# Transformer block: causal attention, layer norms and gated feed-forward over eight batches

A Trainium2 kernel in raw Bass, and a series of changes to it. Each change is traced through the code, then its result is given.

The kernel runs causal attention with 16 heads over `B` = 8 batches of 512 tokens, in four head groups per batch, then a residual sum, a normalisation, a SiLU-gated feed-forward layer and a second normalisation. The sync queue moves inputs, the high and low parts of Q and K, and the negated row maxima; TensorE does the transposes and products, ScalarE the PSUM copies and exponentials, VectorE the maxima and divisions, and GpSimd the masks and the splitting of maxima. Projections, weight transposes and scores share the two PSUM pairs `st_ps`, which TensorE and ScalarE take in turn through their own `next_pair` counters, while maxima rotate through the three banks `mx_ps`. Maxima run `LAG` = 2 groups ahead of the scores that subtract them. Each engine runs its own program, and counting semaphores order every handover.

## The inputs

The reference program's inputs, by name, type and shape:

~~~text
L0_attn_x: float32 [8, 512, 128]
L0_attn_w_qkv: float32 [128, 384]
L0_ffn_w_gate: int32 [384, 128]
L0_ffn_w_up: int32 [384, 128]
L0_ffn_w_down: int32 [128, 384]
~~~

## The kernel

This version passes the check below.

~~~python
from contextlib import ExitStack
import concourse.bass as bass
from concourse import mybir
F32 = mybir.dt.float32
F32R = mybir.dt.float32r
BF16 = mybir.dt.bfloat16
I32 = mybir.dt.int32
ALU = mybir.AluOpType
ACT = mybir.ActivationFunctionType
AX = mybir.AxisListType
P = 128
B, T, C = 8, 512, 128
H, D = 16, 8
HID = 384
NB = T // P
HG = 4
NG = H // HG
GROUPS = B * NG
SLOTS = 5
UNITS = 2 * SLOTS
TERMS = 4
KD = TERMS * D
KM = KD + 1
KS = KD + 3
MX = 10
LAG = 2
VW = 32
MASKED = -3.0e38
SM_SCALE = 1.0 / float(D) ** 0.5
W_SCALE = 1.0 / 127.0
EPS = 1e-5
HC = HID // P
SCR = 16 * 4
LOADED = 16 * 4
NM_LOADED = 16 * 2
def key_block_place(hh, j):
    return ((hh, 0), (HG + hh, 0), (2 * HG + hh % 2, 256 * (hh // 2)), (HG + hh, 384))[j]
def max_blocks(k):
    if k < HG:
        return [(k, 3, 0)]
    if k < 2 * HG:
        return [(k - HG, 2, 0), (k - HG, 0, 384)]
    return [(k - 2 * HG, 1, 0), (k - 2 * HG + 2, 1, 256)]
MX_PLACE = (0, 1, 2, 3, 6, 7, 8, 9, 10, 11)
NM_PLACE = 4
OT_PLACE = 5
def attention_ffn(nc, x, w_qkv, w_gate, w_up, w_down, out):
    ctx = ExitStack()
    with ctx:
        def sb(name, shape, dt):
            return ctx.enter_context(nc.sbuf_tensor(name, shape, dt))
        def sem(name):
            return ctx.enter_context(nc.semaphore(name))
        psum = ctx.enter_context(nc.psum_tensor("psum", [P, 8, 512], F32))
        st_ps = [psum[:, 0:2, :], psum[:, 2:4, :]]
        mx_ps = [psum[:, 4, :], psum[:, 5, :], psum[:, 6, :]]
        pv_ps = psum[:, 7, :]
        identf = sb("identf", [P, P], F32)
        tri_f = sb("tri_f", [P, 4, P], F32)
        tri = sb("tri", [P, 4, P], BF16)
        wqkv = sb("wqkv", [P, 3 * C], F32)
        wraw = sb("wraw", [P, 3, HID], I32)
        wdeq = sb("wdeq", [P, 3, HID], F32)
        wT = sb("wT", [P, 3, HID], F32)
        xa = [sb(f"xa{u}", [P, NB, C], F32) for u in range(2)]
        xT = sb("xT", [P, T], F32)
        res = sb("res", [P, B * NB, C], F32)
        parts = sb("parts", [P, 2, 2, T], F32)
        qx = [sb(f"qx{u}", [P, 2 * NG, T], F32) for u in range(2)]
        kx = [sb(f"kx{u}", [P, 2 * NG, T], F32) for u in range(2)]
        vx = [sb(f"vx{u}", [P, NB * H * VW + VW // 2], F32) for u in range(2)]
        nm = [sb(f"nm{u}", [P, HG, 8], F32) for u in range(2)]
        nm_parts = sb("nm_parts", [P, P], F32)
        nm_T = [sb(f"nm_T{u}", [2 * HG * NB, P], F32) for u in range(2)]
        pt = [sb(f"pt{u}", [P, UNITS, 512], F32) for u in range(2)]
        oT = sb("oT", [P, T], F32)
        rsum = sb("rsum", [P, 2 * NB * HG], F32)
        attn = sb("attn", [P, NB, C], F32)
        scr_q = [nc.dram_tensor(f"scr_q{u}", (H * D, TERMS, T), F32, kind="Internal").ap() for u in range(2)]
        scr_k = [nc.dram_tensor(f"scr_k{u}", (H * D, TERMS, T), F32, kind="Internal").ap() for u in range(2)]
        stats = sb("stats", [P, 2, NB, 6], F32)
        mv = sb("mv", [P, 2, NB, 2], F32)
        veps = sb("veps", [P, 2, NB], F32)
        rstd = sb("rstd", [P, 2, NB], F32)
        minus_half = sb("minus_half", [P, NB], F32)
        x1 = [sb(f"x1_{u}", [P, NB, C], F32) for u in range(2)]
        x1T = [sb(f"x1T{u}", [P, T], F32) for u in range(2)]
        sg = [sb(f"sg{u}", [P, T], F32) for u in range(2)]
        hid = sb("hid", [P, HC, T], F32)
        r2 = sb("r2", [P, NB, C], F32)
        yo = [sb(f"yo{u}", [P, NB, C], F32) for u in range(2)]
        x_in = [sem(f"x_in{u}") for u in range(2)]
        res_in = sem("res_in")
        w_in = sem("w_in")
        wff_in = sem("wff_in")
        ident_made = sem("ident_made")
        tri_step = sem("tri_step")
        tri_made = sem("tri_made")
        rows_set = sem("rows_set")
        v_zeroed = sem("v_zeroed")
        v_ones = sem("v_ones")
        small_set = sem("small_set")
        pool_gate = sem("pool_gate")
        dve_gate = sem("dve_gate")
        xt_made = sem("xt_made")
        xt_copied = sem("xt_copied")
        q_made = sem("q_made")
        k_made = sem("k_made")
        v_made = sem("v_made")
        v_copied = sem("v_copied")
        hi_made = sem("hi_made")
        lo_made = sem("lo_made")
        scr_written = sem("scr_written")
        qk_loaded = [[sem(f"qk_loaded{u}{g}") for g in range(NG)] for u in range(2)]
        mx_full = sem("mx_full")
        mx_reduced = sem("mx_reduced")
        nm_made = sem("nm_made")
        nm_hi = sem("nm_hi")
        nm_split = sem("nm_split")
        nm_turned = sem("nm_turned")
        nm_copied = sem("nm_copied")
        nm_loaded = sem("nm_loaded")
        st_full = sem("st_full")
        exp_done = sem("exp_done")
        diag_done = sem("diag_done")
        pv_done = sem("pv_done")
        ot_copied = sem("ot_copied")
        o_turned = sem("o_turned")
        rs_made = sem("rs_made")
        attn_made = sem("attn_made")
        res_made = sem("res_made")
        out_stored = [sem(f"out_stored{u}") for u in range(2)]
        wff_deq = sem("wff_deq")
        wff_turned = sem("wff_turned")
        wff_copied = sem("wff_copied")
        st1_made = sem("st1_made")
        mv1_made = sem("mv1_made")
        ve1_made = sem("ve1_made")
        rstd1_made = sem("rstd1_made")
        x1_made = sem("x1_made")
        x1_turned = sem("x1_turned")
        x1t_copied = sem("x1t_copied")
        gate_full = sem("gate_full")
        up_full = sem("up_full")
        silu_done = sem("silu_done")
        hid_made = sem("hid_made")
        y_full = sem("y_full")
        r2_made = sem("r2_made")
        st2_made = sem("st2_made")
        mv2_made = sem("mv2_made")
        ve2_made = sem("ve2_made")
        rstd2_made = sem("rstd2_made")
        yo_made = sem("yo_made")
        x_v = x.rearrange("b (n p) c -> b p n c", p=P)
        out_v = out.rearrange("b (n p) c -> b p n c", p=P)
        def bodies(eng, body):
            with eng.Fori(0, (B - 2) // 2) as i:
                for u in range(2):
                    body(i, u, True, True)
            body((B - 2) // 2, 0, False, True)
            body((B - 2) // 2, 1, False, False)
        def fills(i, u, n):
            return i + (u + n // NG) // 2 + 1, (u + n // NG) % 2
        def whole_batches(eng, step):
            step(0, 0, True, False)
            with eng.Fori(0, (B - 4) // 2) as i:
                step(2 * i + 1, 1, False, False)
                step(2 * i + 2, 0, False, False)
            step(B - 3, 1, False, False)
            step(B - 2, 0, False, False)
            step(B - 1, 1, False, True)
        block = ctx.enter_context(nc.Block())
        @block.sync
        def _(sp):
            def x_of(b):
                return x_v[bass.ds(b, 1)].rearrange("a p n c -> (a p) n c")
            def write_parts(b, u):
                for n, scr in enumerate((scr_q[u], scr_k[u])):
                    for part, made in enumerate((hi_made, lo_made)):
                        sp.wait_ge(made, 2 * b + n + 1)
                        terms = (scr[:, 2 * part:2 * part + 2, :], scr[:, part::2, :])[n]
                        sp.dma_start(terms, parts[:, n, part, :].unsqueeze(1).to_broadcast([P, 2, T])).then_inc(scr_written, 16)
            def read_rows(b, u, g):
                half, par = g // 2, g % 2
                sp.wait_ge(scr_written, SCR * b + SCR)
                for dst, scr in ((qx[u], scr_q[u]), (kx[u], scr_k[u])):
                    src = scr.rearrange("(a e y d) r t -> a y (d r) e t", a=2, e=2, y=4, d=D)
                    for f in range(2):
                        sp.dma_start(dst[64 * f:64 * f + KD, 2 * g:2 * g + 2, :],
                                     src[half, 2 * f + par]).then_inc(qk_loaded[u][g], 16)
            def load_negmax(m, u, g):
                sp.wait_ge(nm_copied, m + 1)
                for f in range(2):
                    sp.dma_start(qx[u][64 * f + KM:64 * f + KS, 2 * g:2 * g + 2, :]
                                 .rearrange("r e (i q) -> r (e i) q", q=P),
                                 nm_T[g % 2][16 * f:16 * f + 16, :]).then_inc(nm_loaded, 16)
            for u in range(2):
                sp.sem_inc(out_stored[u], 16)
            sp.dma_start(xa[0][:], x_of(0)).then_inc(x_in[0], 16)
            sp.dma_start(wqkv[:], w_qkv).then_inc(w_in, 16)
            sp.dma_start(xa[1][:], x_of(1)).then_inc(x_in[1], 16)
            for n, w in enumerate((w_gate, w_up)):
                sp.dma_start(wraw[:, n, :].rearrange("p (c d) -> p c d", c=HC),
                             w.rearrange("(c p) d -> p c d", p=P)).then_inc(wff_in, 16)
            sp.dma_start(wraw[:, 2, :], w_down).then_inc(wff_in, 16)
            write_parts(0, 0)
            sp.wait_ge(rows_set, 2)
            for g in range(NG):
                read_rows(0, 0, g)
            load_negmax(0, 0, 0)
            load_negmax(1, 0, 1)
            write_parts(1, 1)
            sp.wait_ge(rows_set, 4)
            for g in range(2):
                read_rows(1, 1, g)
            def body(i, u, prep, more):
                b = 2 * i + u
                for n in range(NG):
                    if more or n + 2 < NG:
                        load_negmax(NG * b + n + 2, fills(i, u, n + 2)[1], (n + 2) % NG)
                    if n == 0:
                        if prep:
                            sp.wait_ge(xt_made, b + 1)
                            sp.dma_start(xa[u][:], x_of(b + 2)).then_inc(x_in[u], 16)
                        sp.dma_start(res[:, bass.ds(NB * b, NB), :], x_of(b)).then_inc(res_in, 16)
                        if more:
                            for g in (2, 3):
                                sp.wait_ge(st_full, SLOTS * NG * b)
                                read_rows(b + 1, 1 - u, g)
                    if n == 2 and prep:
                        for g in range(NG):
                            sp.wait_ge(qk_loaded[u][g], LOADED * fills(i, u, 0)[0])
                        write_parts(b + 2, u)
                    if n == 3 and prep:
                        sp.wait_ge(st_full, SLOTS * NG * b + SLOTS * 2)
                        for g in range(2):
                            read_rows(b + 2, u, g)
            bodies(sp, body)
            with sp.Fori(0, B // 2) as i:
                for u in range(2):
                    sp.wait_ge(yo_made, NB * 2 * i + NB * (u + 1))
                    sp.dma_start(out_v[bass.ds(2 * i + u, 1)].rearrange("a p n c -> (a p) n c"),
                                 yo[u][:]).then_inc(out_stored[u], 16)
            for u in range(2):
                sp.wait_ge(out_stored[u], 16 + 16 * (B // 2))
        @block.tensor
        def _(pe):
            turn = [0]
            def next_pair():
                turn[0] += 1
                return st_ps[(turn[0] - 1) % 2]
            def transposes4(dst, src):
                for n in range(NB):
                    last = pe.transpose(dst[:, P * n:P * n + P], src[:, P * n:P * n + P], identf[:])
                return last
            def turn_x(b, i, u, dst):
                pe.wait_ge(x_in[u], 16 * i + 16)
                transposes4(dst, xa[u][:].rearrange("p n c -> p (n c)")).then_inc(xt_made, 1)
            def project_qk(b, pair):
                pe.wait_ge(xt_copied, b + 1)
                for n in range(2):
                    pe.matmul(pair[:, n, :], wqkv[:, C * n:C * n + C], xT[:],
                              start=True, stop=True).then_inc((q_made, k_made)[n], 1)
            def project_v(b, dst):
                pe.wait_ge(xt_copied, b + 1)
                for n in range(NB):
                    last = pe.matmul(dst[:, C * n:C * n + C], xT[:, P * n:P * n + P], wqkv[:, 2 * C:3 * C],
                                     start=True, stop=True)
                last.then_inc(v_made, 1)
            def turn_negmax(m):
                pe.wait_ge(nm_split, m + 1)
                pe.transpose(mx_ps[NM_PLACE % 3][:, 0:P], nm_parts[:], identf[:]).then_inc(nm_turned, 1)
            def turn_out(hf):
                pe.wait_ge(ot_copied, hf + 2)
                transposes4(mx_ps[OT_PLACE % 3], oT[:]).then_inc(o_turned, 1)
            def scores(u, g, s):
                pair = next_pair()
                for bank in (2 * s, 2 * s + 1):
                    blocks = [(hh, j) for hh in range(HG) for j in range(NB) if key_block_place(hh, j)[0] == bank]
                    for n, (hh, j) in enumerate(blocks):
                        col, width, at = key_block_place(hh, j)[1], T - P * j, 64 * (hh % 2)
                        last = pe.matmul(pair[:, bank % 2, col:col + width],
                                         kx[u][at:at + KS, 2 * g + hh // 2, P * j:P * j + P].bitcast(F32R),
                                         qx[u][at:at + KS, 2 * g + hh // 2, P * j:T].bitcast(F32R),
                                         start=(n == 0), stop=(n == len(blocks) - 1), skip_group_check=True)
                last.then_inc(st_full, 1)
            def maxima(u, g, k):
                bank, at = mx_ps[MX_PLACE[k] % 3], 64 * (k % 2)
                blocks = max_blocks(k)
                for n, (hh, i, col) in enumerate(blocks):
                    width = P * (i + 1)
                    pe.matmul(bank[:, col:col + width],
                              qx[u][at:at + KM, 2 * g + hh // 2, P * i:P * i + P].bitcast(F32R),
                              kx[u][at:at + KM, 2 * g + hh // 2, 0:width].bitcast(F32R),
                              start=(n == 0), stop=False, skip_group_check=True)
                diag = [(col + P * i) // P for _, i, col in blocks]
                diagonal = bank.rearrange("p (m c) -> p m c", c=P)[:, diag[0]:NB:max(1, diag[-1] - diag[0]), :]
                for part in range(2):
                    dst = diagonal[:, :, 64 * part:64 * part + 64]
                    mask = tri[at:at + 64, 2 + part, 0:64 * len(diag)].rearrange("p (m c) -> p m c", c=64)
                    last = pe.matmul(dst, tri[at:at + 64, part, :], mask, start=False, stop=(part == 1),
                                     skip_group_check=True)
                last.then_inc(mx_full, 1)
            def values(G, u, g, j):
                half, par = g // 2, g % 2
                pe.wait_ge(diag_done, NB * G + (1, 2, 4, 3)[j])
                for hh in range(HG):
                    bank, col = key_block_place(hh, j)
                    at = (j * H + 8 * half + 2 * hh + par) * VW + (VW // 2) * (1 - par)
                    last = pe.matmul(pv_ps[VW * hh:VW * hh + VW, P * j:T], vx[u][:, at:at + VW],
                                     pt[g % 2][:, bank, col:col + T - P * j], start=(j == 0 and par == 0),
                                     stop=(j == NB - 1 and par == 1), skip_group_check=True)
                if j == NB - 1:
                    last.then_inc(pv_done, 1)
            def group(G, S=None, M=None, NM=None, PV=None, X=None, OT=None):
                for s in range(SLOTS):
                    if S is not None:
                        u, g, freed = S
                        if s == 0:
                            pe.wait_ge(nm_loaded, NM_LOADED * G + NM_LOADED)
                            for sem_, value in freed:
                                pe.wait_ge(sem_, value)
                        elif s == SLOTS - 1 and X is not None:
                            pe.wait_ge(exp_done, SLOTS * G + SLOTS - 1)
                        elif not (isinstance(G, int) and G == 0 and s == 1):
                            pe.wait_ge(exp_done, SLOTS * G + s - 1)
                        else:
                            pe.wait_ge(wff_copied, 3)
                        scores(u, g, s)
                    if M is not None:
                        m, um, gm, filled = M
                        if s == 0:
                            pe.wait_ge(qk_loaded[um][gm], LOADED * filled)
                        for k in (2 * s, 2 * s + 1):
                            if not (isinstance(m, int) and m == 0 and k < 3):
                                if k == 5 and NM is not None:
                                    pe.wait_ge(nm_copied, NM + 1)
                                elif k == 6 and OT is not None:
                                    pe.wait_ge(attn_made, OT + 2)
                                elif k != 5:
                                    pe.wait_ge(mx_reduced, MX * m + (-2, -1, 0, 1, 4, 0, 3, 5, 6, 7)[k])
                            maxima(um, gm, k)
                    if s == 1 and NM is not None:
                        pe.wait_ge(mx_reduced, MX * M[0] + 2 if M is not None else MX * GROUPS)
                        turn_negmax(NM)
                    if s == 2 and OT is not None:
                        pe.wait_ge(mx_reduced, MX * M[0] + 3 if M is not None else MX * GROUPS)
                        turn_out(OT)
                    if PV is not None and s in (1, 2, 4):
                        b, u, n = PV
                        if s == 1:
                            pe.wait_ge(exp_done, SLOTS * (G - 1) + SLOTS)
                            if n == 0:
                                pe.wait_ge(v_copied, b + 1)
                            if n % 2 == 0:
                                pe.wait_ge(ot_copied, 2 * b + n // 2 + 1)
                        for j in {1: (0,), 2: (1,), 4: (2, 3)}[s]:
                            values(G - 1, u, n, j)
                    if s == 3 and X is not None:
                        pe.wait_ge(exp_done, SLOTS * G + 3)
                        X(next_pair())
            pe.wait_ge(ident_made, 1)
            pair = next_pair()
            turn_x(0, 0, 0, pair[:, 0, :])
            pe.wait_ge(w_in, 16)
            project_qk(0, next_pair())
            pair = next_pair()
            project_v(0, pair[:, 0, :])
            turn_x(1, 0, 1, pair[:, 1, :])
            pe.wait_ge(rows_set, 2)
            pe.wait_ge(tri_made, 4)
            group(-2, M=(0, 0, 0, 1))
            pe.wait_ge(wff_deq, 3)
            pe.wait_ge(lo_made, 2)
            pair = next_pair()
            for n in range(3):
                if n == 2:
                    pe.wait_ge(v_copied, 1)
                    pe.wait_ge(xt_copied, 2)
                    pair = next_pair()
                for c in range(HC):
                    last = pe.transpose(pair[:, n % 2, P * c:P * c + P], wdeq[:, n, P * c:P * c + P], identf[:])
                last.then_inc(wff_turned, 1)
            group(-1, M=(1, 0, 1, 1), NM=0)
            def take_qk(pair):
                project_qk(1, pair)
            group(0, S=(0, 0, [(wff_copied, 2)]), M=(2, 0, 2, 1), NM=1, X=take_qk)
            pe.wait_ge(rows_set, 4)
            def body(i, u, prep, more):
                b = 2 * i + u
                def take_v_x(pair):
                    project_v(b + 1, pair[:, 0, :])
                    if prep:
                        turn_x(b + 2, i + 1, u, pair[:, 1, :])
                for n in range(NG):
                    G = NG * b + n + 1
                    S = M = X = None
                    if more or n + 1 < NG:
                        freed = [(exp_done, SLOTS * G - 1)]
                        if n == 0 and more:
                            freed = freed + [(lo_made, 2 * b + 4)]
                        if n == 1 and more:
                            freed = [(v_copied, b + 2)] + ([(xt_copied, b + 3)] if prep else [])
                        if n == 2 and prep:
                            freed = [(lo_made, 2 * b + 6)]
                        S = (fills(i, u, n + 1)[1], (n + 1) % NG, freed)
                    if more or n + 1 + LAG < NG:
                        filled, um = fills(i, u, n + 1 + LAG)
                        M = (G + LAG, um, (n + 1 + LAG) % NG, filled)
                    if n == 0 and more:
                        X = take_v_x
                    if n == 1 and prep:
                        def X(pair):
                            project_qk(b + 2, pair)
                    group(G, S, M, G + 1 if more or n + 2 < NG else None, (b, u, n), X,
                          None if n % 2 else 2 * b + n // 2 - 1)
            bodies(pe, body)
            pe.wait_ge(attn_made, 2 * B)
            turn_out(2 * B - 1)
            def turn_x1(c, u):
                pe.wait_ge(x1_made, NB * c + NB)
                if not (isinstance(c, int) and c == 0):
                    pe.wait_ge(x1t_copied, c)
                transposes4(psum[:, 0, :], x1[u][:].rearrange("p n c -> p (n c)")).then_inc(x1_turned, 1)
            def ffn(c, u, first, last_one):
                pe.wait_ge(x1t_copied, c + 1)
                for m in range(HC):
                    k = HC * u + m
                    if not (first and m < 2):
                        pe.wait_ge(silu_done, HC * c + m - 1)
                        pe.wait_ge(hid_made, HC * c + m - 1)
                    pe.matmul(psum[:, 1 + k % 2, :], wT[:, 0, P * m:P * m + P], x1T[u][:],
                              start=True, stop=True).then_inc(gate_full, 1)
                    pe.matmul(psum[:, 3 + k % 2, :], wT[:, 1, P * m:P * m + P], x1T[u][:],
                              start=True, stop=True).then_inc(up_full, 1)
                if not last_one:
                    turn_x1(c + 1, 1 - u)
                if not first:
                    pe.wait_ge(r2_made, c)
                for m in range(HC):
                    pe.wait_ge(hid_made, HC * c + m + 1)
                    for n in range(NB):
                        last = pe.matmul(psum[:, 5, C * n:C * n + C], hid[:, m, P * n:P * n + P],
                                         wT[:, 2, P * m:P * m + P], start=(m == 0 and n == 0),
                                         stop=(m == HC - 1 and n == NB - 1), skip_group_check=True)
                last.then_inc(y_full, 1)
            turn_x1(0, 0)
            whole_batches(pe, ffn)
        @block.scalar
        def _(act):
            copy = ACT.Copy
            turn = [0]
            def next_pair():
                turn[0] += 1
                return st_ps[(turn[0] - 1) % 2]
            def copy_xt(b, src):
                act.wait_ge(xt_made, b + 1)
                if not (isinstance(b, int) and b == 0):
                    act.wait_ge(k_made, b)
                    act.wait_ge(v_made, b)
                act.activation(xT[:], src, copy).then_inc(xt_copied, 1)
            def first_parts(b, pair):
                for n in range(2):
                    act.wait_ge((q_made, k_made)[n], b + 1)
                    if n == 0 and not (isinstance(b, int) and b == 0):
                        act.wait_ge(scr_written, SCR * b)
                    act.activation(parts[:, n, 0, :].bitcast(F32R), pair[:, n, :], copy).then_inc(hi_made, 1)
            def copy_v(b, u, src):
                act.wait_ge(v_made, b + 1)
                if not (isinstance(b, int) and b < 2):
                    act.wait_ge(pv_done, NG * b - NG)
                v_at = vx[u][:, 0:NB * H * VW].rearrange("p (n h w) -> p n h w", n=NB, h=H)
                act.activation(v_at[:, :, :, VW // 2:VW // 2 + D], src.rearrange("p (n h d) -> p n h d", n=NB, h=H),
                               copy).then_inc(v_copied, 1)
            def exp_slot(G, g, s):
                act.wait_ge(st_full, SLOTS * G + s + 1)
                if s == 0 and not (isinstance(G, int) and G < 2):
                    act.wait_ge(pv_done, G - 1)
                act.activation(pt[g % 2][:, 2 * s:2 * s + 2, :], next_pair(), ACT.Exp,
                               scale=SM_SCALE).then_inc(exp_done, 1)
            def copy_negmax(m, g):
                act.wait_ge(nm_turned, m + 1)
                if not (isinstance(m, int) and m < 2):
                    act.wait_ge(nm_loaded, NM_LOADED * (m - 1))
                act.activation(nm_T[g % 2][:], mx_ps[NM_PLACE % 3][0:2 * HG * NB, 0:P], copy).then_inc(nm_copied, 1)
            def copy_out(hf):
                act.wait_ge(pv_done, 2 * hf + 2)
                act.wait_ge(o_turned, hf + 1)
                act.activation(oT[:], pv_ps, copy).then_inc(ot_copied, 1)
            copy_xt(0, next_pair()[:, 0, :])
            first_parts(0, next_pair())
            pair = next_pair()
            copy_xt(1, pair[:, 1, :])
            act.wait_ge(v_ones, 2)
            copy_v(0, 0, pair[:, 0, :])
            pair = next_pair()
            for n in range(3):
                if n == 2:
                    pair = next_pair()
                act.wait_ge(wff_turned, n + 1)
                act.activation(wT[:, n, :], pair[:, n % 2, 0:HID], copy).then_inc(wff_copied, 1)
            copy_negmax(0, 0)
            for s in range(SLOTS):
                exp_slot(0, 0, s)
                if s == 1:
                    copy_negmax(1, 1)
                if s == 3:
                    first_parts(1, next_pair())
            def body(i, u, prep, more):
                b = 2 * i + u
                for n in range(NG):
                    G = NG * b + n + 1
                    for s in range(SLOTS):
                        if more or n + 1 < NG:
                            exp_slot(G, (n + 1) % NG, s)
                        if s == 1 and (more or n + 2 < NG):
                            copy_negmax(G + 1, n)
                        if s == 3:
                            if n == 0 and more:
                                pair = next_pair()
                                copy_v(b + 1, 1 - u, pair[:, 0, :])
                                if prep:
                                    copy_xt(b + 2, pair[:, 1, :])
                            if n == 1 and prep:
                                first_parts(b + 2, next_pair())
                    if n % 2 == 1:
                        copy_out(2 * b + n // 2)
            bodies(act, body)
            def copy_x1t(c, u):
                act.wait_ge(x1_turned, c + 1)
                if not (isinstance(c, int) and c < 2):
                    act.wait_ge(up_full, HC * c - HC)
                act.activation(x1T[u][:], psum[:, 0, :], copy).then_inc(x1t_copied, 1)
            def ffn(c, u, first, last_one):
                for m in range(HC):
                    k = HC * u + m
                    act.wait_ge(gate_full, HC * c + m + 1)
                    if not (first and m < 2):
                        act.wait_ge(hid_made, HC * c + m - 1)
                    act.activation(sg[k % 2][:], psum[:, 1 + k % 2, :], ACT.Silu).then_inc(silu_done, 1)
                if not last_one:
                    copy_x1t(c + 1, 1 - u)
            copy_x1t(0, 0)
            whole_batches(act, ffn)
        @block.vector
        def _(dve):
            turn = [0]
            def low_parts(b, pair):
                for n in range(2):
                    dve.wait_ge(hi_made, 2 * b + n + 1)
                    dve.tensor_tensor(parts[:, n, 1, :].bitcast(F32R), pair[:, n, :], parts[:, n, 0, :],
                                      ALU.subtract).then_inc(lo_made, 1)
            def reduce_group(M, g, after_k5=None, after_k7=None):
                best = nm[g % 2]
                for k in range(MX):
                    if k == 6 and after_k5 is not None:
                        after_k5()
                    if k == 8 and after_k7 is not None:
                        after_k7()
                    if k == 0 and not (isinstance(M, int) and M < 2):
                        dve.wait_ge(nm_split, M - 1)
                    dve.wait_ge(mx_full, MX * M + k + 1)
                    bank = mx_ps[MX_PLACE[k] % 3]
                    if k < HG:
                        dst, src = best[:, k, 6:7], bank
                    elif k < 2 * HG:
                        dst, src = best[:, k - HG, 0:4], bank.rearrange("p (j c) -> p j c", j=4)
                    else:
                        dst = best[:, k - 2 * HG::2, 4]
                        src = bank.rearrange("p (e c) -> p e c", e=2)
                    dve.tensor_reduce(dst, src, AX.X, ALU.max, negate=True).then_inc(mx_reduced, 1)
                dve.wait_ge(mx_reduced, MX * M + 2 * HG)
                dve.tensor_reduce(best[:, :, 5], best[:, :, 0:3], AX.X, ALU.min).then_inc(nm_made, 1)
            def normalise(hf, half, b):
                dve.wait_ge(o_turned, hf + 2)
                turned = mx_ps[OT_PLACE % 3]
                dve.reciprocal(rsum[:], turned.rearrange("p (r w) -> p r w", w=VW // 2)[:, :, D]).then_inc(rs_made, 1)
                if half == 0:
                    dve.wait_ge(res_made, b + 1)
                dve.wait_ge(rs_made, hf + 2)
                dve.tensor_tensor(attn[:, :, 64 * half:64 * half + 64].rearrange("p n (r d) -> p n r d", d=D),
                                  turned.rearrange("p (n r w) -> p n r w", n=NB, w=VW // 2)[:, :, :, 0:D],
                                  rsum[:].rearrange("p (n r) -> p n r", n=NB).unsqueeze(3)
                                  .to_broadcast([P, NB, 2 * HG, D]), ALU.mult).then_inc(attn_made, 1)
            dve.memset(qx[0][:], 0.0).then_inc(rows_set, 1)
            dve.memset(oT[:], 1.0).then_inc(ot_copied, 1)
            low_parts(0, st_ps[1])
            reduce_group(0, 0)
            reduce_group(1, 1)
            reduce_group(2, 2, after_k7=lambda: low_parts(1, st_ps[1]))
            turn[0] = 6 + SLOTS
            def body(i, u, prep, more):
                b = 2 * i + u
                for n in range(NG):
                    G = NG * b + n + 1
                    last = not more and n + 1 == NG
                    def normalise_half():
                        normalise(2 * b + n // 2 - 1, (n // 2 + 1) % 2, b)
                    def next_low_parts():
                        low_parts(b + 2, st_ps[turn[0] % 2])
                    turn[0] += SLOTS - 1
                    if more or n + 1 + LAG < NG:
                        reduce_group(G + LAG, (n + 1 + LAG) % NG, None if n % 2 else normalise_half,
                                     next_low_parts if n == 1 and prep else None)
                    elif n % 2 == 0:
                        normalise_half()
                    turn[0] += 1
                    if n == 0 and more or n == 1 and prep:
                        turn[0] += 1
            bodies(dve, body)
            def norm_stats(src, k, st_made, mv_made, count):
                for n in range(NB):
                    dve.bn_stats(stats[:, k, n, :], src(n)).then_inc(st_made, 1)
                dve.wait_ge(st_made, count)
                dve.sem_inc(dve_gate, 1)
                for n in range(NB):
                    dve.bn_aggr(mv[:, k, n, :], stats[:, k, n, :]).then_inc(mv_made, 1)
            def stats1(c):
                dve.wait_ge(res_made, c + 2)
                if not (isinstance(c, int) and c == 0):
                    dve.wait_ge(ve1_made, c)
                    dve.wait_ge(x1_made, NB * c)
                norm_stats(lambda n: res[:, bass.ds(NB * c + n, 1), :].rearrange("p a c -> p (a c)"), 0, st1_made,
                           mv1_made, NB * c + NB)
            def norm1(c, u):
                dve.wait_ge(rstd1_made, c + 1)
                if not (isinstance(c, int) and c < 2):
                    dve.wait_ge(x1_turned, c - 1)
                    dve.wait_ge(r2_made, c - 1)
                for n in range(NB):
                    dve.tensor_scalar(x1[u][:, n, :], res[:, bass.ds(NB * c + n, 1), :].rearrange("p a c -> p (a c)"),
                                      mv[:, 0, n, 0:1], rstd[:, 0, n:n + 1], ALU.subtract, ALU.mult).then_inc(x1_made, 1)
            def ffn(c, u, first, last_one):
                for m in range(HC):
                    k = HC * u + m
                    dve.wait_ge(silu_done, HC * c + m + 1)
                    dve.wait_ge(up_full, HC * c + m + 1)
                    if not first and m == 0:
                        dve.wait_ge(y_full, c)
                    dve.tensor_tensor(hid[:, m, :], psum[:, 3 + k % 2, :], sg[k % 2][:], ALU.mult).then_inc(hid_made, 1)
                    if m == 0 and not last_one:
                        norm1(c + 1, 1 - u)
                if not (last_one or isinstance(c, int) and c == B - 2):
                    stats1(c + 2)
                dve.wait_ge(y_full, c + 1)
                if not first:
                    dve.wait_ge(yo_made, NB * c)
                dve.tensor_tensor(r2[:].rearrange("p n c -> p (n c)"), psum[:, 5, :],
                                  x1[u][:].rearrange("p n c -> p (n c)"), ALU.add).then_inc(r2_made, 1)
                dve.wait_ge(r2_made, c + 1)
                norm_stats(lambda n: r2[:, n, :], 1, st2_made, mv2_made, NB * c + NB)
            stats1(0)
            norm1(0, 0)
            stats1(1)
            normalise(2 * B - 1, 1, B - 1)
            whole_batches(dve, ffn)
        @block.gpsimd
        def _(pool):
            pool.sem_inc(res_made, 1)
            pool.memset(identf[:], 0.0).then_inc(small_set, 1)
            pool.wait_ge(small_set, 1)
            pool.affine_select(out=identf[:], in_=identf[:], pattern=[[-1, P]], compare_op=ALU.not_equal, fill=1.0,
                               base=0, channel_multiplier=1).then_inc(ident_made, 1)
            pool.memset(tri_f[:], 0.0).then_inc(small_set, 1)
            pool.wait_ge(ident_made, 1)
            pool.memset(kx[0][:], 1.0).then_inc(rows_set, 1)
            pool.wait_ge(small_set, 2)
            pool.wait_ge(rows_set, 2)
            n = 0
            for f in range(2):
                half = tri_f[64 * f:64 * f + 64]
                for part in range(2):
                    pool.affine_select(out=half[:, part, :], in_=half[:, part, :], pattern=[[-1, P]],
                                       compare_op=ALU.not_equal, fill=1.0, base=64 * part,
                                       channel_multiplier=1).then_inc(tri_step, 1)
                    for m in range(2):
                        keys = half[:, 2 + part, 64 * m:64 * m + 64]
                        pool.affine_select(out=keys, in_=keys, pattern=[[-1, 64]], compare_op=ALU.is_ge, fill=MASKED,
                                           base=0, channel_multiplier=1).then_inc(tri_step, 1)
                n += 6
                pool.wait_ge(tri_step, n)
                pool.affine_select(out=half[:, 3, :], in_=half[:, 3, :], pattern=[[0, P]], compare_op=ALU.not_equal,
                                   fill=MASKED, base=-63, channel_multiplier=1).then_inc(tri_step, 1)
                row = half[:, 1, 0:64]
                pool.affine_select(out=row, in_=row, pattern=[[0, 64]], compare_op=ALU.not_equal,
                                   fill=1.0, base=-63, channel_multiplier=1).then_inc(tri_step, 1)
                last = half[:, 1, 64:P]
                pool.affine_select(out=last, in_=last, pattern=[[1, 64]], compare_op=ALU.not_equal,
                                   fill=0.0, base=-126, channel_multiplier=1).then_inc(tri_step, 1)
                n += 3
            pool.wait_ge(tri_step, n)
            for part in range(4):
                pool.tensor_scalar(tri[:, part, :], tri_f[:, part, :], 1.0, 0.0, ALU.mult, ALU.add).then_inc(tri_made, 1)
            pool.memset(minus_half[:], -0.5).then_inc(small_set, 1)
            pool.memset(nm_parts[:], 0.0).then_inc(small_set, 1)
            for u in range(2):
                pool.memset(vx[u][:], 0.0).then_inc(v_zeroed, 1)
                pool.wait_ge(v_zeroed, u + 1)
                pool.memset(vx[u][:, 0:NB * H * VW].rearrange("p (s w) -> p s w", w=VW)[:, :, VW // 2 + D:VW // 2 + D + 1],
                            1.0).then_inc(v_ones, 1)
            pool.wait_ge(wff_in, 48)
            for n in range(3):
                pool.tensor_scalar(wdeq[:, n, :], wraw[:, n, :], W_SCALE, 0.0, ALU.mult, ALU.add).then_inc(wff_deq, 1)
            pool.wait_ge(wff_deq, 3)
            pool.memset(qx[1][:], 0.0).then_inc(rows_set, 1)
            pool.memset(kx[1][:], 1.0).then_inc(rows_set, 1)
            pool.wait_ge(rows_set, 4)
            pool.wait_ge(small_set, 4)
            def split_negmax(M, g):
                def rows(part):
                    return nm_parts[:, 0:32].rearrange("p (f r e i) -> p e f r i", f=2, r=2, e=2)[:, :, :, part, :]
                best = nm[g % 2][:, :, 3:7].rearrange("p (e f) i -> p e f i", e=2)
                pool.wait_ge(nm_made, M + 1)
                pool.wait_ge(mx_reduced, MX * M + MX)
                if not (isinstance(M, int) and M == 0):
                    pool.wait_ge(nm_turned, M)
                pool.sem_inc(pool_gate, 1)
                pool.tensor_scalar(rows(0).bitcast(F32R), best, 1.0, 0.0, ALU.mult, ALU.add).then_inc(nm_hi, 1)
                pool.wait_ge(nm_hi, M + 1)
                pool.tensor_tensor(rows(1), best, rows(0), ALU.subtract).then_inc(nm_split, 1)
            def clear_diagonal(G, g, s):
                for j in {1: (0,), 3: (1, 3), 4: (2,)}[s]:
                    bank, col = key_block_place(0, j)
                    step = 256 if j == 2 else 512
                    blocks = (pt[g % 2][:].rearrange("p b q -> p (b q)")[:, 512 * bank:512 * bank + HG * step]
                              .rearrange("p (h q) -> p h q", h=HG)[:, :, col:col + P])
                    pool.wait_ge(exp_done, SLOTS * G + s + 1)
                    pool.sem_inc(pool_gate, 1)
                    pool.affine_select(out=blocks, in_=blocks, pattern=[[0, HG], [1, P]], compare_op=ALU.is_ge,
                                       fill=0.0, base=0, channel_multiplier=-1).then_inc(diag_done, 1)
            def add_attention(b):
                pool.wait_ge(res_in, 16 * b + 16)
                pool.wait_ge(attn_made, 2 * b + 3)
                x_b = res[:, bass.ds(NB * b, NB), :]
                pool.tensor_tensor(x_b, x_b, attn[:], ALU.add).then_inc(res_made, 1)
            split_negmax(0, 0)
            split_negmax(1, 1)
            for s in (1, 3, 4):
                clear_diagonal(0, 0, s)
            split_negmax(2, 0)
            def body(i, u, prep, more):
                b = 2 * i + u
                for n in range(NG):
                    G = NG * b + n + 1
                    if more or n + 1 < NG:
                        for s in (1, 3, 4):
                            clear_diagonal(G, (n + 1) % NG, s)
                    if more or n + 1 + LAG < NG:
                        split_negmax(G + LAG, (n + 1 + LAG) % NG)
                if more:
                    add_attention(b)
            bodies(pool, body)
            def inverse_deviation(c, k, mv_made, ve_made, rstd_made):
                pool.wait_ge(mv_made, NB * c + NB)
                pool.sem_inc(pool_gate, 1)
                pool.tensor_scalar(veps[:, k, :], mv[:, k, :, 1], 1.0, EPS, ALU.mult, ALU.add).then_inc(ve_made, 1)
                pool.wait_ge(ve_made, c + 1)
                pool.tensor_tensor(rstd[:, k, :], veps[:, k, :], minus_half[:], ALU.pow).then_inc(rstd_made, 1)
            def norm2(c, u):
                pool.wait_ge(rstd2_made, c + 1)
                if not (isinstance(c, int) and c < 2):
                    pool.wait_ge(out_stored[u], 8 * (c - u) + 16)
                pool.sem_inc(pool_gate, 1)
                for n in range(NB):
                    pool.tensor_scalar(yo[u][:, n, :], r2[:, n, :], mv[:, 1, n, 0:1], rstd[:, 1, n:n + 1],
                                       ALU.subtract, ALU.mult).then_inc(yo_made, 1)
            def ffn(c, u, first, last_one):
                if not (last_one or isinstance(c, int) and c == B - 2):
                    inverse_deviation(c + 2, 0, mv1_made, ve1_made, rstd1_made)
                inverse_deviation(c, 1, mv2_made, ve2_made, rstd2_made)
                norm2(c, u)
            inverse_deviation(0, 0, mv1_made, ve1_made, rstd1_made)
            inverse_deviation(1, 0, mv1_made, ve1_made, rstd1_made)
            add_attention(B - 1)
            whole_batches(pool, ffn)
_INS = ["L0_attn_x", "L0_attn_w_qkv", "L0_ffn_w_gate", "L0_ffn_w_up", "L0_ffn_w_down"]
def kernel(**inputs):
    import numpy as np
    import concourse.bacc as bacc
    from concourse.bass_utils import run_bass_kernel_spmd
    nc = bacc.Bacc("TRN2", target_bir_lowering=False, num_devices=1)
    arrays, args = {}, []
    for name in _INS:
        a = np.ascontiguousarray(inputs[name])
        arrays[name] = a
        args.append(nc.dram_tensor(name, a.shape, mybir.dt.from_np(a.dtype), kind="ExternalInput").ap())
    out = nc.dram_tensor("out", (B, T, C), F32, kind="ExternalOutput").ap()
    attention_ffn(nc, *args, out)
    return run_bass_kernel_spmd(nc, [arrays], core_ids=[0]).results[0]["out"]
~~~

## The check

Each version is built for the chip and then run in the instruction-level simulator with its race detector on. The run must end, and the outputs must be finite and agree with the reference within bounds. A version can fail by a data race (a PSUM bank conflict among them), a semaphore race, a deadlock, NaN or inf, wrong values, a read of memory that it has not written, or a refusal by the build. The simulator fills memory that was never written with NaN and refuses most reads of bytes that still belong to an earlier tile.

## Change 1, to the kernel above

~~~diff
--- before.py
+++ after.py
@@ -207,12 +207,12 @@
             sp.wait_ge(rows_set, 2)
             for g in range(NG):
                 read_rows(0, 0, g)
-            load_negmax(0, 0, 0)
-            load_negmax(1, 0, 1)
             write_parts(1, 1)
             sp.wait_ge(rows_set, 4)
+            load_negmax(0, 0, 0)
             for g in range(2):
                 read_rows(1, 1, g)
+            load_negmax(1, 0, 1)
             def body(i, u, prep, more):
                 b = 2 * i + u
                 for n in range(NG):
@@ -367,24 +367,24 @@
             pair = next_pair()
             project_v(0, pair[:, 0, :])
             turn_x(1, 0, 1, pair[:, 1, :])
-            pe.wait_ge(rows_set, 2)
-            pe.wait_ge(tri_made, 4)
-            group(-2, M=(0, 0, 0, 1))
+            pe.wait_ge(lo_made, 2)
+            project_qk(1, next_pair())
             pe.wait_ge(wff_deq, 3)
-            pe.wait_ge(lo_made, 2)
+            pe.wait_ge(v_copied, 1)
+            pe.wait_ge(xt_copied, 2)
             pair = next_pair()
             for n in range(3):
                 if n == 2:
-                    pe.wait_ge(v_copied, 1)
-                    pe.wait_ge(xt_copied, 2)
+                    pe.wait_ge(lo_made, 4)
                     pair = next_pair()
                 for c in range(HC):
                     last = pe.transpose(pair[:, n % 2, P * c:P * c + P], wdeq[:, n, P * c:P * c + P], identf[:])
                 last.then_inc(wff_turned, 1)
+            pe.wait_ge(rows_set, 2)
+            pe.wait_ge(tri_made, 4)
+            group(-2, M=(0, 0, 0, 1))
             group(-1, M=(1, 0, 1, 1), NM=0)
-            def take_qk(pair):
-                project_qk(1, pair)
-            group(0, S=(0, 0, [(wff_copied, 2)]), M=(2, 0, 2, 1), NM=1, X=take_qk)
+            group(0, S=(0, 0, [(wff_copied, 2)]), M=(2, 0, 2, 1), NM=1)
             pe.wait_ge(rows_set, 4)
             def body(i, u, prep, more):
                 b = 2 * i + u
@@ -397,8 +397,6 @@
                     S = M = X = None
                     if more or n + 1 < NG:
                         freed = [(exp_done, SLOTS * G - 1)]
-                        if n == 0 and more:
-                            freed = freed + [(lo_made, 2 * b + 4)]
                         if n == 1 and more:
                             freed = [(v_copied, b + 2)] + ([(xt_copied, b + 3)] if prep else [])
                         if n == 2 and prep:
@@ -490,9 +488,10 @@
             copy_xt(0, next_pair()[:, 0, :])
             first_parts(0, next_pair())
             pair = next_pair()
-            copy_xt(1, pair[:, 1, :])
             act.wait_ge(v_ones, 2)
             copy_v(0, 0, pair[:, 0, :])
+            copy_xt(1, pair[:, 1, :])
+            first_parts(1, next_pair())
             pair = next_pair()
             for n in range(3):
                 if n == 2:
@@ -504,8 +503,6 @@
                 exp_slot(0, 0, s)
                 if s == 1:
                     copy_negmax(1, 1)
-                if s == 3:
-                    first_parts(1, next_pair())
             def body(i, u, prep, more):
                 b = 2 * i + u
                 for n in range(NG):
@@ -584,10 +581,11 @@
                                   .to_broadcast([P, NB, 2 * HG, D]), ALU.mult).then_inc(attn_made, 1)
             dve.memset(qx[0][:], 0.0).then_inc(rows_set, 1)
             dve.memset(oT[:], 1.0).then_inc(ot_copied, 1)
+            dve.sem_inc(rs_made, 1)
             low_parts(0, st_ps[1])
-            reduce_group(0, 0)
-            reduce_group(1, 1)
-            reduce_group(2, 2, after_k7=lambda: low_parts(1, st_ps[1]))
+            low_parts(1, st_ps[1])
+            for M in range(LAG + 1):
+                reduce_group(M, M)
             turn[0] = 6 + SLOTS
             def body(i, u, prep, more):
                 b = 2 * i + u
~~~

The change projects and splits batch 1's Q and K before the weight transposes and first maxima, issues the first `load_negmax` calls later, and adds a `dve.sem_inc` of `rs_made`. Two things are to be checked: whether all engines use the same `st_ps` pair for each early step, and whether each `rs_made` wait in `normalise` is met only after that call's reciprocal has written `rsum`.

TensorE's six `next_pair` turns give pair 0 to batch 0's x, pair 1 to `project_qk(0, next_pair())`, pair 0 to batch 0's V and batch 1's x, pair 1 to `project_qk(1, next_pair())`, pair 0 to two weights and pair 1 to the third. ScalarE calls `next_pair` in that order, with `first_parts(1, next_pair())` fourth, and VectorE names `st_ps[1]` in both `low_parts` calls. The pairs agree.

In `normalise` the reciprocal writes `rsum`, `dve.wait_ge(rs_made, hf + 2)` follows, and the next instruction reads `rsum`. The first call passes `hf` = 2 * 0 + 0 - 1 = -1, so it waits for 1, the count that its own reciprocal brings. But `dve.sem_inc(rs_made, 1)` runs before the first reduction and has already set the count to 1.

Both instructions are on VectorE, where the Trainium skill, "VectorE: DVE Perf Modes", says that program order without a semaphore does not make a read after a write safe. The multiplication into `attn` can take `rsum` before the reciprocal has written it, which is a data race.

Verdict: it fails with a data race.

Result: the version failed with a data race.

~~~text
RaceCondition: Single-core race (core 0)
READ(rsum) without proper synchronization with prior op WRITE(rsum) which is DVE instruction #46, but this READ is only synchronized with DVE instructions through #43.
Prior Instruction I-3427 : DVE Reciprocal wait:S[o_turned]>=R[DVE_tmp_3424] out=[dt.float32@rsum_set:[[32, 128], [1, 32]]] in=[dt.float32@psum_set+3080:[[4096, 128], [16, 32]]]  update:S[rs_made]++1
Current Instruction I-3429 : DVE TensorTensor wait:S[rs_made]>=R[DVE_tmp_3424] out=[dt.float32@attn_set+64:[[512, 128], [128, 4], [1, 64]]] in=[dt.float32@psum_set+3072:[[4096, 128], [16, 32], [1, 8]], dt.float32@rsum_set:[[32, 128], [1, 32], [0, 8]]] op=AluOpType.mult  update:S[attn_made]++1
~~~

## Change 2, to the kernel above

~~~diff
--- before.py
+++ after.py
@@ -41,9 +41,9 @@
     if k < 2 * HG:
         return [(k - HG, 2, 0), (k - HG, 0, 384)]
     return [(k - 2 * HG, 1, 0), (k - 2 * HG + 2, 1, 256)]
-MX_PLACE = (0, 1, 2, 3, 6, 7, 8, 9, 10, 11)
+MX_PLACE = (0, 1, 2, 3, 5, 6, 7, 8, 9, 10)
 NM_PLACE = 4
-OT_PLACE = 5
+OT_PLACE = 11
 def attention_ffn(nc, x, w_qkv, w_gate, w_up, w_down, out):
     ctx = ExitStack()
     with ctx:
@@ -207,12 +207,12 @@
             sp.wait_ge(rows_set, 2)
             for g in range(NG):
                 read_rows(0, 0, g)
-            load_negmax(0, 0, 0)
-            load_negmax(1, 0, 1)
             write_parts(1, 1)
             sp.wait_ge(rows_set, 4)
+            load_negmax(0, 0, 0)
             for g in range(2):
                 read_rows(1, 1, g)
+            load_negmax(1, 0, 1)
             def body(i, u, prep, more):
                 b = 2 * i + u
                 for n in range(NG):
@@ -367,24 +367,24 @@
             pair = next_pair()
             project_v(0, pair[:, 0, :])
             turn_x(1, 0, 1, pair[:, 1, :])
-            pe.wait_ge(rows_set, 2)
-            pe.wait_ge(tri_made, 4)
-            group(-2, M=(0, 0, 0, 1))
+            pe.wait_ge(lo_made, 2)
+            project_qk(1, next_pair())
             pe.wait_ge(wff_deq, 3)
-            pe.wait_ge(lo_made, 2)
+            pe.wait_ge(v_copied, 1)
+            pe.wait_ge(xt_copied, 2)
             pair = next_pair()
             for n in range(3):
                 if n == 2:
-                    pe.wait_ge(v_copied, 1)
-                    pe.wait_ge(xt_copied, 2)
+                    pe.wait_ge(lo_made, 4)
                     pair = next_pair()
                 for c in range(HC):
                     last = pe.transpose(pair[:, n % 2, P * c:P * c + P], wdeq[:, n, P * c:P * c + P], identf[:])
                 last.then_inc(wff_turned, 1)
+            pe.wait_ge(rows_set, 2)
+            pe.wait_ge(tri_made, 4)
+            group(-2, M=(0, 0, 0, 1))
             group(-1, M=(1, 0, 1, 1), NM=0)
-            def take_qk(pair):
-                project_qk(1, pair)
-            group(0, S=(0, 0, [(wff_copied, 2)]), M=(2, 0, 2, 1), NM=1, X=take_qk)
+            group(0, S=(0, 0, [(wff_copied, 2)]), M=(2, 0, 2, 1), NM=1)
             pe.wait_ge(rows_set, 4)
             def body(i, u, prep, more):
                 b = 2 * i + u
@@ -397,8 +397,6 @@
                     S = M = X = None
                     if more or n + 1 < NG:
                         freed = [(exp_done, SLOTS * G - 1)]
-                        if n == 0 and more:
-                            freed = freed + [(lo_made, 2 * b + 4)]
                         if n == 1 and more:
                             freed = [(v_copied, b + 2)] + ([(xt_copied, b + 3)] if prep else [])
                         if n == 2 and prep:
@@ -490,9 +488,10 @@
             copy_xt(0, next_pair()[:, 0, :])
             first_parts(0, next_pair())
             pair = next_pair()
-            copy_xt(1, pair[:, 1, :])
             act.wait_ge(v_ones, 2)
             copy_v(0, 0, pair[:, 0, :])
+            copy_xt(1, pair[:, 1, :])
+            first_parts(1, next_pair())
             pair = next_pair()
             for n in range(3):
                 if n == 2:
@@ -504,8 +503,6 @@
                 exp_slot(0, 0, s)
                 if s == 1:
                     copy_negmax(1, 1)
-                if s == 3:
-                    first_parts(1, next_pair())
             def body(i, u, prep, more):
                 b = 2 * i + u
                 for n in range(NG):
@@ -585,9 +582,9 @@
             dve.memset(qx[0][:], 0.0).then_inc(rows_set, 1)
             dve.memset(oT[:], 1.0).then_inc(ot_copied, 1)
             low_parts(0, st_ps[1])
-            reduce_group(0, 0)
-            reduce_group(1, 1)
-            reduce_group(2, 2, after_k7=lambda: low_parts(1, st_ps[1]))
+            low_parts(1, st_ps[1])
+            for M in range(LAG + 1):
+                reduce_group(M, M)
             turn[0] = 6 + SLOTS
             def body(i, u, prep, more):
                 b = 2 * i + u
~~~

The change renumbers `MX_PLACE` and `OT_PLACE`, and moves batch 1's Q and K projection and split ahead of the weight transposes and first maxima, with the first `load_negmax` calls later. Two things are to be checked: whether the waits in `maxima` and `turn_out` cover the last read of each `mx_ps` bank now selected, and whether all engines use the same `st_ps` pair for each early step.

`MX_PLACE[k] % 3` now sends the ten maxima steps to `mx_ps` banks 0, 1, 2, 0, 2, 0, 1, 2, 0, 1. Bank 0 is last used in a group by k = 8, whose reduction brings `mx_reduced` to 10m + 9. The next group's k = 0 writes bank 0 after a wait with offset -2, which for m = 1 is 8. In `group(-1, M=(1, 0, 1, 1), NM=0)` TensorE may therefore write while VectorE still reads k = 8 of m = 0.

`turn_out` is short too: `OT_PLACE % 3` is 2, k = 4 also uses bank 2 and is read at count 10m + 5, and the call waits for 10m + 3. It first runs in group 1, so the k = 0 write is met first.

For `st_ps`, TensorE and ScalarE both take pairs 0, 1, 0, 1, 0, 1, and `low_parts(1, st_ps[1])` matches turn four. The maxima race remains: the Trainium skill, "PSUM — Partial Sum Buffer", says that two engines on one bank and quadrant collide.

Verdict: it fails with a data race.

Result: the version failed with a data race.

~~~text
PsumBankConflict: PSUM bank conflict (core 0): PE WRITE(psum) and the earlier DVE READ(psum) both use PSUM bank 4, partitions 0-31, and nothing orders them: the earlier instruction is DVE instruction #15 and engine PE is only synchronized with DVE instructions through #14. Two engines may not access one 2048-byte PSUM bank within the same 32-partition quadrant at the same time, reads included and whether or not their bytes overlap (here partitions 0-127 on DVE and 0-127 on PE): the bank is one single-ported RAM per partition and the hardware does not arbitrate. On trn2 the NEFF runs to completion and NRT reports TRAINIUM_NC_ERROR_TYPE_PSUM_COLLISION (NRT_EXEC_COMPLETED_WITH_ERR, code 1004), a colliding read can return corrupted data and a colliding Activation or DVE write is mostly dropped; measured for every pairing of a PE write, an Activation read or write and a DVE read or write in one block, clean across quadrants and across banks. Order the two with a semaphore wait, or put them on different banks. (neuron-cc's scheduler fences such pairs, in a pass concourse does not run; Tile serializes the accesses to each PSUM bank.)
[cut]
~~~

## Change 3, to the kernel above

~~~diff
--- before.py
+++ after.py
@@ -41,9 +41,9 @@
     if k < 2 * HG:
         return [(k - HG, 2, 0), (k - HG, 0, 384)]
     return [(k - 2 * HG, 1, 0), (k - 2 * HG + 2, 1, 256)]
-MX_PLACE = (0, 1, 2, 3, 6, 7, 8, 9, 10, 11)
+MX_PLACE = (0, 1, 2, 3, 5, 6, 7, 8, 9, 10)
 NM_PLACE = 4
-OT_PLACE = 5
+OT_PLACE = 11
 def attention_ffn(nc, x, w_qkv, w_gate, w_up, w_down, out):
     ctx = ExitStack()
     with ctx:
@@ -207,12 +207,12 @@
             sp.wait_ge(rows_set, 2)
             for g in range(NG):
                 read_rows(0, 0, g)
-            load_negmax(0, 0, 0)
-            load_negmax(1, 0, 1)
             write_parts(1, 1)
             sp.wait_ge(rows_set, 4)
+            load_negmax(0, 0, 0)
             for g in range(2):
                 read_rows(1, 1, g)
+            load_negmax(1, 0, 1)
             def body(i, u, prep, more):
                 b = 2 * i + u
                 for n in range(NG):
~~~

The change renumbers `MX_PLACE` and `OT_PLACE`, and on the sync queue puts `write_parts(1, 1)` and the second `rows_set` wait ahead of the first `load_negmax` calls. Two things are to be checked: whether the waits in `maxima` and `turn_out` cover the last read of each `mx_ps` bank now selected, and whether `write_parts(1, 1)` can finish its `hi_made` and `lo_made` waits before `load_negmax(0, 0, 0)` is issued.

`MX_PLACE[k] % 3` is now 0, 1, 2, 0, 2, 0, 1, 2, 0, 1 over the ten steps. Bank `mx_ps[0]` is last filled by k = 8, and for m = 0 VectorE's read of it is `mx_reduced` increment 9. In `group(-1, M=(1, 0, 1, 1), NM=0)` k = 0 writes that bank after waiting for 10 - 2 = 8, the reduction of k = 7 in another bank. TensorE can overwrite scores that the ninth reduction is reading. `turn_out` is short as well, 10m + 3 against k = 4's 10m + 5 in bank 2, but first runs in group 1.

`write_parts(1, 1)` waits for `hi_made` at 3, which `first_parts(1, next_pair())` sends after exponential slot 3 of group 0. That slot needs `st_full`, `scores` needs `nm_loaded` at 32, and `load_negmax(0, 0, 0)` stands behind `write_parts(1, 1)`: a closed circle.

That circle holds TensorE only at group 0. Group -1 comes earlier, and its `read_rows(0, 0, g)` were issued before `write_parts(1, 1)`, so the unordered write to `mx_ps[0]` is met first.

Verdict: it fails with a data race.

Result: the version failed with a data race.

~~~text
PsumBankConflict: PSUM bank conflict (core 0): PE WRITE(psum) and the earlier DVE READ(psum) both use PSUM bank 4, partitions 0-31, and nothing orders them: the earlier instruction is DVE instruction #13 and engine PE is only synchronized with DVE instructions through #12. Two engines may not access one 2048-byte PSUM bank within the same 32-partition quadrant at the same time, reads included and whether or not their bytes overlap (here partitions 0-127 on DVE and 0-127 on PE): the bank is one single-ported RAM per partition and the hardware does not arbitrate. On trn2 the NEFF runs to completion and NRT reports TRAINIUM_NC_ERROR_TYPE_PSUM_COLLISION (NRT_EXEC_COMPLETED_WITH_ERR, code 1004), a colliding read can return corrupted data and a colliding Activation or DVE write is mostly dropped; measured for every pairing of a PE write, an Activation read or write and a DVE read or write in one block, clean across quadrants and across banks. Order the two with a semaphore wait, or put them on different banks. (neuron-cc's scheduler fences such pairs, in a pass concourse does not run; Tile serializes the accesses to each PSUM bank.)
[cut]
~~~

## Change 4, to the kernel above

~~~diff
--- before.py
+++ after.py
@@ -207,12 +207,12 @@
             sp.wait_ge(rows_set, 2)
             for g in range(NG):
                 read_rows(0, 0, g)
-            load_negmax(0, 0, 0)
-            load_negmax(1, 0, 1)
             write_parts(1, 1)
             sp.wait_ge(rows_set, 4)
+            load_negmax(0, 0, 0)
             for g in range(2):
                 read_rows(1, 1, g)
+            load_negmax(1, 0, 1)
             def body(i, u, prep, more):
                 b = 2 * i + u
                 for n in range(NG):
@@ -367,24 +367,24 @@
             pair = next_pair()
             project_v(0, pair[:, 0, :])
             turn_x(1, 0, 1, pair[:, 1, :])
-            pe.wait_ge(rows_set, 2)
-            pe.wait_ge(tri_made, 4)
-            group(-2, M=(0, 0, 0, 1))
+            pe.wait_ge(lo_made, 2)
+            project_qk(1, next_pair())
             pe.wait_ge(wff_deq, 3)
-            pe.wait_ge(lo_made, 2)
+            pe.wait_ge(v_copied, 1)
+            pe.wait_ge(xt_copied, 2)
             pair = next_pair()
             for n in range(3):
                 if n == 2:
-                    pe.wait_ge(v_copied, 1)
-                    pe.wait_ge(xt_copied, 2)
+                    pe.wait_ge(lo_made, 4)
                     pair = next_pair()
                 for c in range(HC):
                     last = pe.transpose(pair[:, n % 2, P * c:P * c + P], wdeq[:, n, P * c:P * c + P], identf[:])
                 last.then_inc(wff_turned, 1)
+            pe.wait_ge(rows_set, 2)
+            pe.wait_ge(tri_made, 4)
+            group(-2, M=(0, 0, 0, 1))
             group(-1, M=(1, 0, 1, 1), NM=0)
-            def take_qk(pair):
-                project_qk(1, pair)
-            group(0, S=(0, 0, [(wff_copied, 2)]), M=(2, 0, 2, 1), NM=1, X=take_qk)
+            group(0, S=(0, 0, [(wff_copied, 2)]), M=(2, 0, 2, 1), NM=1)
             pe.wait_ge(rows_set, 4)
             def body(i, u, prep, more):
                 b = 2 * i + u
@@ -397,8 +397,6 @@
                     S = M = X = None
                     if more or n + 1 < NG:
                         freed = [(exp_done, SLOTS * G - 1)]
-                        if n == 0 and more:
-                            freed = freed + [(lo_made, 2 * b + 4)]
                         if n == 1 and more:
                             freed = [(v_copied, b + 2)] + ([(xt_copied, b + 3)] if prep else [])
                         if n == 2 and prep:
@@ -490,9 +488,10 @@
             copy_xt(0, next_pair()[:, 0, :])
             first_parts(0, next_pair())
             pair = next_pair()
-            copy_xt(1, pair[:, 1, :])
             act.wait_ge(v_ones, 2)
             copy_v(0, 0, pair[:, 0, :])
+            copy_xt(1, pair[:, 1, :])
+            first_parts(1, next_pair())
             pair = next_pair()
             for n in range(3):
                 if n == 2:
@@ -504,8 +503,6 @@
                 exp_slot(0, 0, s)
                 if s == 1:
                     copy_negmax(1, 1)
-                if s == 3:
-                    first_parts(1, next_pair())
             def body(i, u, prep, more):
                 b = 2 * i + u
                 for n in range(NG):
@@ -585,9 +582,9 @@
             dve.memset(qx[0][:], 0.0).then_inc(rows_set, 1)
             dve.memset(oT[:], 1.0).then_inc(ot_copied, 1)
             low_parts(0, st_ps[1])
-            reduce_group(0, 0)
-            reduce_group(1, 1)
-            reduce_group(2, 2, after_k7=lambda: low_parts(1, st_ps[1]))
+            low_parts(1, st_ps[1])
+            for M in range(LAG + 1):
+                reduce_group(M, M)
             turn[0] = 6 + SLOTS
             def body(i, u, prep, more):
                 b = 2 * i + u
~~~

The change projects and splits batch 1's Q and K before the weight transposes and first maxima, issues the first `load_negmax` calls later, and drops one `lo_made` wait. Two things are to be checked: whether every `st_ps` pair is fully read before reuse and is the same on all engines, and whether `write_parts(1, 1)` can finish without anything that follows `load_negmax(0, 0, 0)`.

On TensorE and ScalarE alike, turn four is pair 1 for batch 1's Q and K, turn five pair 0 for two weights, turn six pair 1 for the third; group 0's scores take turns 7 to 11. VectorE names `st_ps[1]` in `low_parts(1, st_ps[1])`. Each reuse has its wait: `lo_made` at 2 before turn four, `v_copied` at 1 and `xt_copied` at 2 before five, `lo_made` at 4 before six, `wff_copied` at 2 and 3 before slots 0 and 1, then `exp_done` two slots back. The dropped `2 * b + 4` is met in the prologue for b = 0, and by the previous batch's `2 * b + 6` at n = 2 otherwise.

`write_parts(1, 1)` needs `hi_made` and `lo_made` at 4. `first_parts(1, next_pair())` needs batch 1's projection and `scr_written` at 64, the four DMAs of `write_parts(0, 0)`; `low_parts(1, st_ps[1])` directly follows batch 0's. `rows_set` reaches 4 from VectorE's first memset and three GpSimd memsets ahead of `split_negmax(0, 0)`. None of these needs `nm_loaded`, so `load_negmax(0, 0, 0)` is reached and group 0 gets its 32.

Verdict: it passes the check.

Result: the version passed the check.

## Change 5, to the kernel above

~~~diff
--- before.py
+++ after.py
@@ -359,6 +359,11 @@
                     if s == 3 and X is not None:
                         pe.wait_ge(exp_done, SLOTS * G + 3)
                         X(next_pair())
+                    if s == SLOTS - 1 and OT is not None:
+                        pe.wait_ge(mx_reduced, MX * M[0] + 8 if M is not None else MX * GROUPS)
+                        if M is None and OT == 2 * B - 1:
+                            pe.wait_ge(attn_made, 2 * B)
+                        turn_out(OT)
             pe.wait_ge(ident_made, 1)
             pair = next_pair()
             turn_x(0, 0, 0, pair[:, 0, :])
@@ -367,11 +372,11 @@
             pair = next_pair()
             project_v(0, pair[:, 0, :])
             turn_x(1, 0, 1, pair[:, 1, :])
-            pe.wait_ge(rows_set, 2)
-            pe.wait_ge(tri_made, 4)
-            group(-2, M=(0, 0, 0, 1))
+            pe.wait_ge(lo_made, 2)
+            project_qk(1, next_pair())
             pe.wait_ge(wff_deq, 3)
-            pe.wait_ge(lo_made, 2)
+            pe.wait_ge(v_copied, 1)
+            pe.wait_ge(xt_copied, 2)
             pair = next_pair()
             for n in range(3):
                 if n == 2:
~~~

The change adds a `turn_out` call in `group`'s last slot, and in the tensor prologue puts `project_qk(1, next_pair())` and two waits in place of `group(-2, M=(0, 0, 0, 1))` and its waits. Two things are to be checked: whether the `mx_reduced` counts awaited in `group(-1)` can be reached from the maxima issued, and whether `turn_out` runs once per half that `o_turned` counts.

`group(-1, M=(1, 0, 1, 1), NM=0)` is now the first to issue maxima. Its k = 0 waits for `mx_reduced` at 10 - 2 = 8, while `reduce_group(0, 0)` waits for `mx_full` at 1, an increment that the blocked step would send. That count cannot be reached. `turn_out` is called at s = 2 and again at s = 4, so `o_turned` rises by two per half where `normalise` counts one, from group 1 onward.

Both faults come after the weight transposes in TensorE's order, and there the pairs already disagree. `project_qk(1, next_pair())` takes turn four, so weights n = 0 and 1 go to pair 0 and n = 2 goes to pair 1, bank 2. ScalarE's prologue is unchanged: its fourth `next_pair` is pair 1, and its copy of n = 0 reads bank 2 once `wff_turned` is 1.

TensorE's waits before n = 2 are `v_copied` at 1 and `xt_copied` at 2, both already met. Its n = 2 writes and ScalarE's read of bank 2 are unordered, a data race.

Verdict: it fails with a data race.

Result: the version failed with a data race.

~~~text
PsumBankConflict: PSUM bank conflict (core 0): Activation READ(psum) and the earlier PE WRITE(psum) both use PSUM bank 2, partitions 0-31, and nothing orders them: the earlier instruction is PE instruction #25 and engine Activation is only synchronized with PE instructions through #19. Two engines may not access one 2048-byte PSUM bank within the same 32-partition quadrant at the same time, reads included and whether or not their bytes overlap (here partitions 0-127 on PE and 0-127 on Activation): the bank is one single-ported RAM per partition and the hardware does not arbitrate. On trn2 the NEFF runs to completion and NRT reports TRAINIUM_NC_ERROR_TYPE_PSUM_COLLISION (NRT_EXEC_COMPLETED_WITH_ERR, code 1004), a colliding read can return corrupted data and a colliding Activation or DVE write is mostly dropped; measured for every pairing of a PE write, an Activation read or write and a DVE read or write in one block, clean across quadrants and across banks. Order the two with a semaphore wait, or put them on different banks. (neuron-cc's scheduler fences such pairs, in a pass concourse does not run; Tile serializes the accesses to each PSUM bank.)
[cut]
~~~
